# A change to a kernel

A Trainium2 kernel in raw Bass. Each change is traced through the code before it is run; then its result is given, and at the end why.

## The inputs

From the reference program:

~~~python
kernel_name = 'mk_xattn_seq_d2_seqx_r8_3ed397'
~~~

The reference program's inputs, by name, type and shape:

~~~text
x: float32 [8, 256, 160]
ctx_768: float32 [8, 1601, 96]
L0_xattn_w_q: float32 [160, 160]
L0_xattn_w_k: float32 [160, 96]
L0_xattn_w_v: float32 [160, 96]
L0_xattn_w_k_dis: float32 [160, 96]
L0_xattn_w_v_dis: float32 [160, 96]
L0_xattn_w_gate: float32 [1, 96]
L0_xattn_b_gate: float32 [1]
L0_xattn_anat_gate_logit: float32 []
L0_xattn_dis_gate_logit: float32 []
L0_xattn_w_out: float32 [160, 160]
L0_xattn_b_out: float32 [160]
L1_xattn_Wq: float32 [160, 160]
L1_xattn_Wk: float32 [96, 160]
L1_xattn_Wv: float32 [96, 160]
L1_xattn_Wq_ca: float32 [4, 160]
L1_xattn_Wk_ca: float32 [96, 160]
L1_xattn_Wv_ca: float32 [96, 160]
L1_xattn_Wout: float32 [160, 160]
L1_xattn_b_out: float32 [160]
~~~

## The kernel

This version passes the check below. Parts that the changes do not touch are left out, as marked.

~~~python
import numpy as np
import concourse.bass as bass
from concourse import mybir
from contextlib import ExitStack
B, S, D, C, NKEY, NCA = 8, 256, 160, 96, 1597, 4
NCTX = NKEY + NCA
P = 128
QT = S // P
H0, D0, T0 = 20, 8, 16
HA = P // D0
HB = H0 - HA
H1, D1 = 8, 20
G, HG = 2, 4
PAD = 32
KT = -(-NKEY // P)
LAST = NKEY - (KT - 1) * P
CH = 400
# ... lines 18 to 23 stand in the diff
NP = 4
PARTS_K = (0, 0, 0, 1, 1, 2)
PARTS_Q = (0, 1, 2, 0, 1, 0)
TERMS = len(PARTS_K)
KR = TERMS * D1
# ... lines 29 to 35 stand in the diff
def offsets(table):
    at, out = 0, {}
    for name, n in table.items():
        out[name] = (at, at + n)
        at += n
# ... lines 41 to 53 stand in the diff
PREP_LINKS = 9
RATE_LINKS = 9
KSTORES = 7
KQ_LINKS = 9
class Batch:
    def __init__(self, i, c):
        self.i, self.c, self.par = i, c, c % 2
    @property
    def n(self):
        return 2 * self.i + self.c
    @property
    def half(self):
        return self.i + self.c // 2
def wait(eng, sem, value):
    if not (isinstance(value, int) and value <= 0):
        eng.wait_ge(sem, value)
def steps(eng, step):
# ... lines 71 to 74 left out
    with eng.Fori(0, 2) as i:
        for c in (1, 2):
            step(Batch(i, c + 2), Batch(i, c + 1), Batch(i, c), Batch(i, c - 1))
    step(one(7), one(6), one(5), one(4))
# ... lines 79 to 85 stand in the diff
    SC1 = float(D1) ** -0.5
    ctx = ExitStack()
    with ctx:
        def sb(name, shape, dt=fp32):
            return ctx.enter_context(nc.sbuf_tensor(name, shape, dt))
        def sem(name):
            return ctx.enter_context(nc.semaphore(name))
        wp = sb("wp", [P, N128])
        wc = sb("wc", [C, N96])
        def W(name, rows=P):
            return wp[0:rows, O128[name][0]:O128[name][1]]
        def Wc(name, rows=C):
            return wc[0:rows, O96[name][0]:O96[name][1]]
        cT = [sb(f"cT{p}", [C, NCTX]) for p in range(2)]
        can = [sb(f"can{p}", [NCA, C]) for p in range(2)]
        sev = sb("sev", [C, 1])
# ... lines 102 to 111 left out
        e0 = sb("e0", [P, QT, 2 * H0 * T0])
# ... lines 113 to 115 left out
        z0a = sb("z0a", [P, S])
        z0b = sb("z0b", [HB * D0, S])
        hT = [sb(f"hT{p}", [P, G, S]) for p in range(2)]
        hn = [sb(f"hn{p}", [P, QT, G * P]) for p in range(2)]
        res = [sb(f"res{p}", [P, QT, D]) for p in range(2)]
        qs = e0[0:SPLIT_A, 0, 0:2 * S]
        qsp = sb("qsp", [SPLIT_A, 3, 2 * S], bf16)
        kr = sb("kr", [P, 2, CH])
        qr = kr[0:SPLIT_A, :, :].rearrange("p a n -> p (a n)")[:, 0:2 * S]
        kspa = sb("kspa", [SPLIT_A, 3, KW], bf16)
        kspb = sb("kspb", [P, 3, 2, CH], bf16)
        ka = [sb(f"ka{p}", [KR + 3, H1, KW], bf16) for p in range(2)]
        qa = [sb(f"qa{p}", [KR + 3, H1, S], bf16) for p in range(2)]
        mx = sb("mx", [P, H1 * QT, NCH])
# ... lines 130 to 133 left out
        pr = sb("pr", [P, NP, HALF * S])
        k2b = sb("k2b", [P, G, HG, NCA])
# ... lines 136 to 145 stand in the diff
        m2 = sb("m2", [NC2, H1])
        d2 = sb("d2", [NC2, H1])
        p2e = sb("p2e", [H1 * NCA, S])
        zc = [sb(f"zc{p}", [P, G, S]) for p in range(2)]
        us = sb("us", [P, G, S])
        rb = sb("rb", [P, G, S])
        o1 = rb[:, :, :].rearrange("p g s -> p (g s)")[:, 0:QT * D]
        bank = [ctx.enter_context(nc.psum_tensor(f"bank{n}", [P, 512], fp32)) for n in range(8)]
        U, SX, M0, M1 = bank[3], bank[4:6], bank[6], bank[7]
        kscr = nc.dram_tensor("kscr", (2, 3, D, KW), bf16).ap()
        qscr = nc.dram_tensor("qscr", (2, 3, D, S), bf16).ap()
        mscr = nc.dram_tensor("mscr", (G, 3, HG * QT, P), bf16).ap()
        w_loaded = sem("w_loaded")
        in_loaded = [sem(f"in_loaded{p}") for p in range(2)]
        ones_loaded = sem("ones_loaded")
        consts = sem("consts")
        m0_full, m0_read = sem("m0_full"), sem("m0_read")
        m1_full, m1_read = sem("m1_full"), sem("m1_read")
        fin_full, fin_read = sem("fin_full"), sem("fin_read")
        sev_ready = sem("sev_ready")
        gz_ready, gz_exp = sem("gz_ready"), sem("gz_exp")
        prep_chain = sem("prep_chain")
        rate_chain = sem("rate_chain")
        split_chain = sem("split_chain")
# ... lines 170 to 176 stand in the diff
        kq_loaded = [[sem(f"kq_loaded{p}{g}") for g in range(G)] for p in range(2)]
        sx_full, sx_read = sem("sx_full"), sem("sx_read")
        msp_ready = sem("msp_ready")
        mscr_done = sem("mscr_done")
        m_loaded = [sem(f"m_loaded{g}") for g in range(G)]
        st_full, exp_done, pv_done = sem("st_full"), sem("exp_done"), sem("pv_done")
        caqb_ready, cm_ready = sem("caqb_ready"), sem("cm_ready")
        cden_ready, pc_ready = sem("cden_ready"), sem("pc_ready")
        s2_exp, p2_ready = sem("s2_exp"), sem("p2_ready")
        res_ready = sem("res_ready")
        u_read, z1_ready = sem("u_read"), sem("z1_ready")
        out_stored = sem("out_stored")
        passed = sem("passed")
        prep_no = lambda b, name: NPREP * b.n + PREP.index(name) + 1
# ... lines 191 to 197 stand in the diff
            return bank[(k + b.par) % ST]
        def last_use(b, k):
# ... lines 200 to 202 left out
        def on_its_own(eng):
            eng.sem_inc(passed, 1)
# ... lines 205 to 263 stand in the diff
        def _(pe):
            def mm(o, lhs, rhs, start=True, stop=True):
                return nc.tensor.matmul(o, lhs, rhs, start=start, stop=stop)
# ... lines 267 to 271 left out
            def prep_piece(b, name):
                p, at = b.par, PREP.index(name)
                wait(pe, m0_read, NPREP * b.n + at)
# ... lines 275 to 281 stand in the diff
                        t = cT[p][:, tok[s]]
                        mm(M0[:, s * T0:(s + 1) * T0], wk[s][:, 0:P], t)
# ... lines 284 to 317 left out
                            last = nc.tensor.transpose(M0[:, o:o + P], e0[:, t, c * P:(c + 1) * P], W("ident"))
# ... lines 319 to 324 left out
                elif name == "h":
                    for g in range(G):
                        o = M0[:, g * S:(g + 1) * S]
                        mm(o, W("wo0a")[:, g * P:(g + 1) * P], z0a[:, :], True, False)
# ... lines 329 to 337 stand in the diff
                        for g in range(G):
                            last = mm(M0[0:SPLIT_A, u * S:(u + 1) * S], w[:, g, u * SPLIT_A:(u + 1) * SPLIT_A],
                                      hT[p][:, g, :], g == 0, g == G - 1)
                last.then_inc(m0_full, 1)
            def rate_piece(b, name):
# ... lines 343 to 355 left out
                elif name == "caq":
                    for g in range(G):
                        last = mm(M1[:, g * NC2:(g + 1) * NC2], Wc("wqca", NCA)[:, g * P:(g + 1) * P],
                                  can[p][:, :])
# ... lines 360 to 381 stand in the diff
                        for a in range(G):
                            last = mm(M1[:, g * NC2:(g + 1) * NC2], w[:, a, g, :], c1T[:, a, :],
# ... lines 384 to 399 left out
                    last = nc.tensor.transpose(M1[0:n, 0:P], nm[:, g * n:(g + 1) * n], W("ident"))
# ... lines 401 to 422 left out
            def values(b, k):
                p = b.par
                g, t, u = unit(k)
                if k % (UNITS // G) == 0:
                    if g == 0:
                        pe.wait_ge(m1_read, rate_no(b, "v4"))
                    wait(pe, u_read, G * b.n + g)
                pe.wait_ge(exp_done, UNITS * b.n + k + 1)
                rows = P if t < KT - 1 else LAST
                if rows < P:
                    on_its_own(pe)
                for j in range(HALF):
                    q = HALF * u + j
                    last = mm(U[PAD * q:PAD * (q + 1), g * S:(g + 1) * S], v[p][0:rows, t, g * HG + q, :],
                              pr[0:rows, k % NP, j * S:(j + 1) * S], t == 0, t == KT - 1)
                last.then_inc(pv_done, 1)
# ... lines 439 to 442 left out
            def project(b):
# ... lines 444 to 449 left out
                last.then_inc(fin_full, 1)
            def step(prep, rate, att, fin):
# ... lines 452 to 482 stand in the diff
            def f(o, i, func=ACT.Copy, **kw):
                return nc.scalar.activation(o, i, func, **kw)
            def prep_piece(b, name):
# ... lines 486 to 497 left out
                elif name in ("t0", "t1", "t2"):
# ... lines 499 to 501 left out
                    f(pT0[:, 2 * n:2 * n + w, :].rearrange("p a s -> p (a s)"), M0[:, 0:w * S]).then_inc(m0_read, 1)
                elif name == "z":
# ... lines 504 to 509 stand in the diff
                    f(qs, M0[0:SPLIT_A, :], scale=SC1).then_inc(m0_read, 1)
            def rate_piece(b, name):
                p = b.par
                if name[0] == "v":
# ... lines 514 to 518 left out
                    f(v[p][0:rows, t0:t1, :, 0:D1],
                      M1[0:rows, 0:(t1 - t0) * D].rearrange("p (t h d) -> p t h d", h=H1, d=D1))\
                        .then_inc(m1_read, 1)
                elif name == "caq":
                    act.wait_ge(m1_full, rate_no(b, name))
                    wait(act, caqb_ready, b.n)
# ... lines 525 to 540 stand in the diff
                elif name == "c2":
                    act.wait_ge(m1_full, rate_no(b, name))
                    f(c2T[:, :, :].rearrange("p g c -> p (g c)"), M1[:, 0:G * NC2], scale=SC1).then_inc(m1_read, 1)
# ... lines 544 to 546 left out
                elif name == "zc":
                    act.wait_ge(m1_full, rate_no(b, name))
                    wait(act, z1_ready, G * (b.n - 1))
                    f(zc[p][:, :, :].rearrange("p g s -> p (g s)"), M1[:, :]).then_inc(m1_read, 1)
            def copy_u(b, g):
                act.wait_ge(pv_done, UNITS * b.n + (g + 1) * (UNITS // G))
# ... lines 553 to 584 stand in the diff
        def _(dve):
            dve.wait_ge(w_loaded, 32)
            mult, add, sub = ALU.mult, ALU.add, ALU.subtract
            def tt(o, a, b, op):
                return nc.vector.tensor_tensor(o, a, b, op)
            def prep_piece(b, name):
# ... lines 591 to 612 left out
                elif name[0] == "k":
                    full()
                    n = int(name[-1])
                    at = KEYS.index(name)
                    dve.wait_ge(k1_ready, len(KEYS) * b.n + at + 1)
                    wait(dve, ksp_ready, len(KEYS) * b.n + at - 1)
                    wait(dve, qsp_ready, b.n)
                    first = kspa[:, 0, n * CH:(n + 1) * CH] if len(name) == 2 else kspb[:, 0, n, :]
                    rows = SPLIT_A if len(name) == 2 else P
                    tt(kr[0:rows, at % 2, :], M0[0:rows, 0:CH], first, sub).then_inc(m0_read, 1)
                elif name in ("s0", "s1", "s2"):
                    full()
                    wait(dve, qsp_ready, b.n)
# ... lines 626 to 640 left out
                elif name == "h":
                    full()
                    for g in range(G):
                        last = nc.vector.scalar_tensor_tensor(out=hT[p][:, g, :], in0=M0[:, g * S:(g + 1) * S],
# ... lines 645 to 655 stand in the diff
                base = RATE_LINKS * b.n
                if name == "ca":
                    full()
                    for g in range(G):
                        tt(k2b[:, g], M1[:, g * NCA:(g + 1) * NCA].unsqueeze(1).broadcast_to([P, HG, NCA]),
                           W("mask_h").unsqueeze(2).broadcast_to([P, HG, NCA]), mult)
                    tt(v2b[:, :], M1[0:H1 * NCA, S:2 * S], W("mask_v2", H1 * NCA), mult).then_inc(m1_read, 1)
# ... lines 663 to 669 stand in the diff
                    s = M1[0:NC2, 0:H1 * NCA].rearrange("p (h t) -> p h t", h=H1)
                    nc.vector.reduce_max(m2[:, :], s, AX.X).then_inc(rate_chain, 1)
                    dve.wait_ge(rate_chain, base + 4)
                    tt(p2[:, :, :], s, m2[:, :].unsqueeze(2).broadcast_to([NC2, H1, NCA]), sub).then_inc(m1_read, 1)
                elif name in ("m0", "m1"):
                    g = int(name[1])
                    full()
                    wait(dve, mscr_done, 16 * (G * b.n + g))
                    at = base + (1, 7)[g]
                    m = M1[0:HG * QT, 0:P]
                    nc.vector.tensor_copy(msp[:, 0, :], m).then_inc(rate_chain, 1)
                    dve.wait_ge(rate_chain, at + 1)
                    tt(mr[:, :], m, msp[:, 0, :], sub).then_inc(m1_read, 1)
                    dve.wait_ge(m1_read, rate_no(b, name))
                    nc.vector.tensor_copy(msp[:, 1, :], mr[:, :]).then_inc(rate_chain, 1)
                    dve.wait_ge(rate_chain, at + 2)
                    tt(msp[:, 2, :], mr[:, :], msp[:, 1, :], sub).then_inc(msp_ready, 1)
            def group_max(b, g):
                n = HG * QT
                dve.wait_ge(sx_read, NMAX * b.n + (g + 1) * n * NCH)
# ... lines 690 to 712 stand in the diff
                        dve.wait_ge(prep_chain, PREP_LINKS * prep.n + 8)
                        nc.vector.reciprocal(d0[:, :, :], d0[:, :, :]).then_inc(prep_chain, 1)
                        dve.wait_ge(prep_chain, PREP_LINKS * prep.n + 9)
                        for s in range(2):
# ... lines 717 to 732 stand in the diff
                        nc.vector.reduce_sum(d2[:, :], p2[:, :, :], AX.X).then_inc(rate_chain, 1)
                        dve.wait_ge(rate_chain, base + 1)
                        nc.vector.reciprocal(d2[:, :], d2[:, :]).then_inc(rate_chain, 1)
# ... lines 736 to 751 stand in the diff
            def tt(o, a, b, op):
                return nc.gpsimd.tensor_tensor(o, a, b, op)
            nc.gpsimd.memset(kspa[0:3, 0, :], 1.0).then_inc(consts, 1)
# ... lines 755 to 758 left out
            def split(b, name):
# ... lines 760 to 763 left out
                else:
                    rows, parts = P, [kspb[:, a, n, :] for a in range(3)]
                pool.wait_ge(m0_read, prep_no(b, name))
                on_its_own(pool)
                nc.gpsimd.tensor_copy(parts[1], kr[0:rows, at % 2, :]).then_inc(split_chain, 1)
                pool.wait_ge(split_chain, KQ_LINKS * b.n + at + 1)
                tt(parts[2], kr[0:rows, at % 2, :], parts[1], ALU.subtract).then_inc(ksp_ready, 1)
            def split_queries(b):
                at = KQ_LINKS * b.n + len(KEYS)
                pool.wait_ge(m0_read, prep_no(b, "q1"))
                wait(pool, qscr_done, 32 * b.n)
                on_its_own(pool)
                nc.gpsimd.tensor_copy(qsp[:, 0, :], qs).then_inc(split_chain, 1)
                pool.wait_ge(split_chain, at + 1)
                tt(qr, qs, qsp[:, 0, :], ALU.subtract).then_inc(split_chain, 1)
                pool.wait_ge(split_chain, at + 2)
                on_its_own(pool)
                nc.gpsimd.tensor_copy(qsp[:, 1, :], qr).then_inc(split_chain, 1)
                pool.wait_ge(split_chain, at + 3)
                tt(qsp[:, 2, :], qr, qsp[:, 1, :], ALU.subtract).then_inc(qsp_ready, 1)
            def load_maxima(b, g):
                pool.wait_ge(msp_ready, G * b.n + g + 1)
                wait(pool, m_loaded[g], 16 * b.n)
                on_its_own(pool)
# ... lines 788 to 792 left out
            def normalise(b, g):
                pool.wait_ge(fin_read, 3 * b.n + g + 1)
                tt(us[:, g, :], us[:, g, :], rb[:, g, :], ALU.mult).then_inc(z_chain, 1)
# ... lines 796 to 831 stand in the diff
                            last = tt(res[rate.par][:, t, :].rearrange("p (h d) -> p h d", d=D1),
# ... lines 833 to 851 stand in the diff
            steps(pool, step)
def kernel(x, ctx_768, L0_xattn_w_q, L0_xattn_w_k, L0_xattn_w_v, L0_xattn_w_k_dis, L0_xattn_w_v_dis,
# ... lines 854 to 858 left out
    def cols(a):
        a = np.asarray(a)
        out = np.zeros((*a.shape[:-1], G, HG, PAD), a.dtype)
        out[..., :D1] = a.reshape(*a.shape[:-1], G, HG, D1)
        return out.reshape(*a.shape[:-1], G * P)
# ... lines 864 to 874 left out
    wo0 = cols(np.asarray(L0_xattn_w_out).T)
# ... lines 876 to 882 stand in the diff
        mask_h=same(r // PAD, np.arange(HG)), mask_v=same(r // T0, np.arange(64) // D0),
        mask_v4=same(r % 64 // T0, np.arange(32) // D0),
        logits=np.stack([np.broadcast_to(np.asarray(a).reshape(()), (P,)) for a in (
            L0_xattn_b_gate, L0_xattn_anat_gate_logit, L0_xattn_dis_gate_logit)], 1),
        wq0=rows(np.asarray(L0_xattn_w_q).T), wo0a=wo0[:P], wo0b=wo0[P:],
        wq1=np.concatenate([wq1, np.zeros((P, G, 2 * SPLIT_A - D), np.float32)], 2),
        wqpp=cols(wq1), wo1=rows(L1_xattn_Wout),
        mask_v2=same(np.arange(H1 * NCA) // NCA, np.arange(G * P) // PAD))
    w128 = table(P, W128, O128, items)
# ... lines 892 to 898 left out
    w96 = table(C, W96, O96, items)
    xp = cols(x)
# ... lines 901 to 907 stand in the diff
    nc = bacc.Bacc("TRN2", target_bir_lowering=False, num_devices=1)
# ... lines 909 to 913 left out
~~~

## The check

Each version is built for the chip and then run in the instruction-level simulator with its race detector on. The run must end, and the outputs must be finite and agree with the reference within bounds. A version can fail by a data race, a semaphore race, a deadlock, NaN or inf, wrong values, a read of memory that it has not written, or a refusal by the build. The simulator fills memory that was never written with NaN and refuses most reads of bytes that still belong to an earlier tile.

## Change 1, to the kernel above

~~~diff
--- before.py
+++ after.py
@@ -18,6 +18,7 @@
 NCH = 4
 KW = CH * NCH
 NC2 = 96
+CT = H1 * NC2 // P
 HALF = 2
 UNITS = G * KT * (HG // HALF)
 ST = 3
@@ -29,7 +30,7 @@
 SPLIT_A = 6 * D1
 SPLIT_B = D - SPLIT_A
 W128 = dict(ident=128, spread=128, mask_a=HA, mask_b=HB, mask_h=HG, mask_v=64, mask_v4=32, b0p=G,
-            b0n=G * P, b1n=D, logits=3, wq0=G * D, wo0a=G * P, wo0b=G * P, wq1=G * 2 * SPLIT_A,
+            b1n=D, logits=3, wq0=G * D, wo0a=G * P, wo0b=G * P, wq1=G * 2 * SPLIT_A,
             wqpp=G * G * P, wo1=G * D, mask_v2=G * P)
 W96 = dict(wk0=D, wkd0=D, wv0=D, wvd0=D, wg=1, repeat=S, wk1=SPLIT_A + 64, wv1=D, wkca=G * P,
            wvca=G * P, wqca=G * P)
@@ -41,13 +42,16 @@
     return out, at
 O128, N128 = offsets(W128)
 O96, N96 = offsets(W96)
-PREP = ["small", "k0", "q0", "k1", "s0", "k2", "s1", "k3", "s2", "kb0", "kb1", "t0", "t1", "t2",
-        "z", "h", "hn", "q1"]
-PREP_SLOT = {2 * n: name for n, name in enumerate(PREP)}
-RATE_SLOT = {1: "v0", 3: "v1", 5: "v2", 7: "v3", 9: "v4", 11: "ca", 13: "caq", 15: "cs0",
-             17: "cs1", 19: "cs2", 21: "cs3", 27: "m0", 31: "ct0", 33: "ct1", 35: "ct2", 37: "ct3",
-             39: "c1", 41: "c2", 43: "sc", 47: "pe", 49: "zc", 52: "m1"}
+PREP_SLOT = {0: "small", 2: "q0", 4: "s0", 6: "s1", 8: "s2", 10: "k0", 12: "k1", 14: "k2",
+             16: "t0", 18: "t1", 20: "t2", 22: "z", 25: "h", 28: "q1", 30: "k3", 32: "kb0",
+             34: "kb1", 37: "hn"}
+PREP = [PREP_SLOT[n] for n in sorted(PREP_SLOT)]
+RATE_SLOT = {2: "ca", 4: "caq", 8: "v0", 10: "cs0", 12: "cs1", 16: "cs2", 18: "v1", 20: "v2",
+             24: "ct0", 26: "ct1", 28: "m0", 30: "ct2", 32: "c1", 34: "v3", 36: "c2", 40: "v4",
+             42: "sc", 46: "pe", 48: "zc", 51: "m1"}
 RATE = [RATE_SLOT[n] for n in sorted(RATE_SLOT)]
+DEN1, OUT, DEN0 = 6, 14, 38
+MAX_SLOTS = 47
 NRATE, NPREP = len(RATE), len(PREP)
 KEYS = ["k0", "k1", "k2", "k3", "kb0", "kb1"]
 NMAX = H1 * QT * NCH
@@ -79,7 +83,7 @@
     step(None, one(7), one(6), one(5))
     step(None, None, one(7), one(6))
     step(None, None, None, one(7))
-def program(nc, x_t, x_n, ctx_t, ca_n, w128, w96, out):
+def program(nc, x_t, ctx_t, ca_n, w128, w96, out):
     fp32, bf16 = mybir.dt.float32, mybir.dt.bfloat16
     ALU, ACT, AX = mybir.AluOpType, mybir.ActivationFunctionType, mybir.AxisListType
     SC0 = 1.0 / float(np.sqrt(D0))
@@ -136,10 +140,10 @@
         v2b = sb("v2b", [H1 * NCA, G * P])
         caq = sb("caq", [P, G, NC2])
         caqb = sb("caqb", [P, G, HG, NC2])
-        cm = sb("cm", [NC2, H1])
-        cden = sb("cden", [NC2, H1])
-        pc = sb("pc", [NC2, H1, S])
-        pcT = sb("pcT", [P, H1, QT, NC2])
+        cm = sb("cm", [P, CT])
+        cden = sb("cden", [P, CT])
+        pc = sb("pc", [P, CT, S])
+        pcT = sb("pcT", [P, QT, CT * P])
         c1T = sb("c1T", [P, G, NC2])
         c2T = sb("c2T", [P, G, NC2])
         p2 = sb("p2", [NC2, H1, NCA])
@@ -170,7 +174,6 @@
         z_chain = sem("z_chain")
         e0_exp, w0_ready, p0_ready = sem("e0_exp"), sem("w0_ready"), sem("p0_ready")
         tok0_ready, tok2_ready = sem("tok0_ready"), sem("tok2_ready")
-        xb_ready = sem("xb_ready")
         k1_ready = sem("k1_ready")
         ksp_ready, qsp_ready = sem("ksp_ready"), sem("qsp_ready")
         kscr_done, qscr_done = sem("kscr_done"), sem("qscr_done")
@@ -191,7 +194,7 @@
         rate_no = lambda b, name: NRATE * b.n + RATE.index(name) + 1
         def chunks_of(k):
             return [(n // (QT * NCH), n // NCH % QT, n % NCH, n)
-                    for n in range(k * NMAX // UNITS, (k + 1) * NMAX // UNITS)]
+                    for n in range(NMAX) if n * MAX_SLOTS // NMAX == k]
         def unit(k):
             return k // (KT * 2), k // 2 % KT, k % 2
         def st_bank(b, k):
@@ -205,59 +208,68 @@
         block = ctx.enter_context(nc.Block())
         @block.sync
         def _(sp):
+            def load_inputs(b):
+                p = b.par
+                sp.dma_start(cT[p][:, :], ctx_t[bass.ds(b.n, 1)].rearrange("a c n -> (a c) n"))\
+                  .then_inc(in_loaded[p], 16)
+                sp.dma_start(hT[p][:, :, :], x_t[bass.ds(b.n, 1)].rearrange("a p g s -> (a p) g s"))\
+                  .then_inc(in_loaded[p], 16)
+                sp.dma_start(can[p][:, :], ca_n[bass.ds(b.n, 1)].rearrange("a t c -> (a t) c"))\
+                  .then_inc(in_loaded[p], 16)
+            load_inputs(Batch(0, 0))
             sp.dma_start(wc[:, :], w96).then_inc(w_loaded, 16)
             sp.dma_start(wp[:, :], w128).then_inc(w_loaded, 16)
             sp.wait_ge(consts, 1)
             for p in range(2):
                 sp.dma_start(ka[p][KR:KR + 3, :, :], kspa[0:3, 0:1, :].broadcast_to([3, H1, KW]))\
                   .then_inc(ones_loaded, 16)
-            def load_parts(b, g):
-                sp.wait_ge(kscr_done, 16 * KSTORES * (b.n + 1))
-                on_its_own(sp)
-                sp.wait_ge(qscr_done, 16 * 2 * (b.n + 1))
-                on_its_own(sp)
+            def load_parts(b, g, stack, scr, parts):
                 wait(sp, st_full, UNITS * (b.n - 2) + (g + 1) * (UNITS // G))
                 on_its_own(sp)
                 for t in range(TERMS):
-                    for stack, scr, parts in ((ka, kscr, PARTS_K), (qa, qscr, PARTS_Q)):
-                        src = scr[b.par, parts[t]].rearrange("(g h d) n -> g d h n", g=G, h=HG)[g]
-                        sp.dma_start(stack[b.par][t * D1:(t + 1) * D1, g * HG:(g + 1) * HG, :], src)\
-                          .then_inc(kq_loaded[b.par][g], 16)
+                    src = scr[b.par, parts[t]].rearrange("(g h d) n -> g d h n", g=G, h=HG)[g]
+                    sp.dma_start(stack[b.par][t * D1:(t + 1) * D1, g * HG:(g + 1) * HG, :], src)\
+                      .then_inc(kq_loaded[b.par][g], 16)
             def step(prep, rate, att, fin):
-                if prep:
-                    p = prep.par
-                    wait(sp, m1_full, NRATE * (prep.n - 2) + RATE.index("c1") + 1)
-                    on_its_own(sp)
-                    wait(sp, res_ready, prep.n - 1)
-                    on_its_own(sp)
-                    sp.dma_start(cT[p][:, :], ctx_t[bass.ds(prep.n, 1)].rearrange("a c n -> (a c) n")).then_inc(in_loaded[p], 16)
-                    sp.dma_start(hT[p][:, :, :], x_t[bass.ds(prep.n, 1)].rearrange("a p g s -> (a p) g s")).then_inc(in_loaded[p], 16)
-                    sp.dma_start(hn[p][:, :, :], x_n[bass.ds(prep.n, 1)].rearrange("a p q d -> (a p) q d")).then_inc(in_loaded[p], 16)
-                    sp.dma_start(can[p][:, :], ca_n[bass.ds(prep.n, 1)].rearrange("a t c -> (a t) c")).then_inc(in_loaded[p], 16)
                 if rate:
-                    load_parts(rate, 1)
+                    load_parts(rate, 1, qa, qscr, PARTS_Q)
+                    load_parts(rate, 1, ka, kscr, PARTS_K)
                 if fin:
                     sp.wait_ge(fin_read, 3 * (fin.n + 1))
                     on_its_own(sp)
-                    sp.dma_start(out[bass.ds(fin.n, 1)].rearrange("a (t q) d -> q (a t) d", q=P), o1.rearrange("p (t d) -> p t d", t=QT))\
-                      .then_inc(out_stored, 16)
+                    sp.dma_start(out[bass.ds(fin.n, 1)].rearrange("a (t q) d -> q (a t) d", q=P),
+                                 o1.rearrange("p (t d) -> p t d", t=QT)).then_inc(out_stored, 16)
                 if prep:
                     wait(sp, kq_loaded[prep.par][1], 16 * 2 * TERMS * prep.half)
                     on_its_own(sp)
-                    sp.wait_ge(ksp_ready, 6 * (prep.n + 1))
-                    on_its_own(sp)
-                    dst = kscr[prep.par].rearrange("a r n -> r a n")
-                    sp.dma_start(dst[0:SPLIT_A], kspa[:, :, :]).then_inc(kscr_done, 16)
-                    for u in range(2):
-                        for a in range(3):
-                            sp.dma_start(kscr[prep.par, a, SPLIT_A:D].rearrange("r (c u n) -> u r c n", c=2, u=2)[u],
-                                         kspb[64 * u:64 * u + SPLIT_B, a, :, :]).then_inc(kscr_done, 16)
                     sp.wait_ge(qsp_ready, prep.n + 1)
                     on_its_own(sp)
                     dst = qscr[prep.par].rearrange("a r n -> r a n")
                     sp.dma_start(dst[0:SPLIT_A], qsp[:, :, 0:S]).then_inc(qscr_done, 16)
                     sp.dma_start(dst[SPLIT_A:D], qsp[0:SPLIT_B, :, S:2 * S]).then_inc(qscr_done, 16)
-                    load_parts(prep, 0)
+                    sp.wait_ge(qscr_done, 32 * (prep.n + 1))
+                    on_its_own(sp)
+                    load_parts(prep, 0, qa, qscr, PARTS_Q)
+                    sp.wait_ge(ksp_ready, len(KEYS) * prep.n + NCH)
+                    on_its_own(sp)
+                    sp.dma_start(kscr[prep.par].rearrange("a r n -> r a n")[0:SPLIT_A], kspa[:, :, :])\
+                      .then_inc(kscr_done, 16)
+                    sp.wait_ge(ksp_ready, len(KEYS) * (prep.n + 1))
+                    on_its_own(sp)
+                    for u in range(2):
+                        for a in range(3):
+                            dst = kscr[prep.par, a, SPLIT_A:D].rearrange("r (c u n) -> u r c n", c=2, u=2)[u]
+                            sp.dma_start(dst, kspb[64 * u:64 * u + SPLIT_B, a, :, :]).then_inc(kscr_done, 16)
+                    sp.wait_ge(kscr_done, 16 * KSTORES * (prep.n + 1))
+                    on_its_own(sp)
+                    load_parts(prep, 0, ka, kscr, PARTS_K)
+                    if not (isinstance(prep.n, int) and prep.n in (0, B - 1)):
+                        sp.wait_ge(m1_full, rate_no(rate, "v4"))
+                        on_its_own(sp)
+                        sp.wait_ge(res_ready, rate.n + 1)
+                        on_its_own(sp)
+                        load_inputs(Batch(prep.i, prep.c + 1))
+            load_inputs(Batch(0, 1))
             steps(sp, step)
             sp.wait_ge(out_stored, 16 * B)
         @block.tensor
@@ -275,7 +287,7 @@
                 wk = [Wc("wk0"), Wc("wkd0")]
                 wv = [Wc("wv0"), Wc("wvd0")]
                 if name == "small":
-                    pe.wait_ge(in_loaded[p], 64 * (b.half + 1))
+                    pe.wait_ge(in_loaded[p], 48 * (b.half + 1))
                     pe.wait_ge(tok0_ready, b.n + 1)
                     for s in range(2):
                         r8 = tok0[:, s, :, :].rearrange("p h k -> p (h k)")
@@ -329,9 +341,9 @@
                         last = mm(o, W("wo0b", 32)[:, g * P:(g + 1) * P], z0b[:, :], False, True)
                 elif name == "hn":
                     for t in range(QT):
-                        o = M0[:, t * G * P:(t + 1) * G * P]
-                        mm(o, z0a[:, t * P:(t + 1) * P], W("wo0a"), True, False)
-                        last = mm(o, z0b[:, t * P:(t + 1) * P], W("wo0b", 32), False, True)
+                        for g in range(G):
+                            last = nc.tensor.transpose(M0[:, (t * G + g) * P:(t * G + g + 1) * P],
+                                                       hT[p][:, g, t * P:(t + 1) * P], W("ident"))
                 elif name == "q1":
                     w = W("wq1").rearrange("p (g d) -> p g d", g=G)
                     for u in range(2):
@@ -360,22 +372,24 @@
                 elif name[:2] == "cs":
                     pe.wait_ge(caqb_ready, b.n + 1)
                     for u in range(2):
-                        h = 2 * int(name[2]) + u
-                        last = mm(M1[0:NC2, u * S:(u + 1) * S], caqb[:, h // HG, h % HG, :],
-                                  hT[p][:, h // HG, :])
+                        g, m = divmod(2 * int(name[2]) + u, CT // G)
+                        last = mm(M1[:, u * S:(u + 1) * S],
+                                  caqb[:, g].rearrange("p h c -> p (h c)")[:, m * P:(m + 1) * P],
+                                  hT[p][:, g, :])
                 elif name[:2] == "ct":
                     pe.wait_ge(pc_ready, b.n + 1)
                     for n in range(4):
-                        h, t = 2 * int(name[2]) + n // 2, n % 2
-                        last = nc.tensor.transpose(M1[:, n * NC2:(n + 1) * NC2], pc[:, h, t * P:(t + 1) * P],
-                                                   W("ident", NC2)[:, 0:NC2])
+                        m, t = 2 * int(name[2]) + n // 2, n % 2
+                        last = nc.tensor.transpose(M1[:, n * P:(n + 1) * P], pc[:, m, t * P:(t + 1) * P],
+                                                   W("ident"))
                 elif name == "c1":
                     for g in range(G):
                         for t in range(QT):
                             for j in range(HG):
                                 last = mm(M1[PAD * j:PAD * (j + 1), g * NC2:(g + 1) * NC2],
                                           hn[p][:, t, g * P + PAD * j:g * P + PAD * (j + 1)],
-                                          pcT[:, g * HG + j, t, :], t == 0, t == QT - 1)
+                                          pcT[:, t, (g * HG + j) * NC2:(g * HG + j + 1) * NC2],
+                                          t == 0, t == QT - 1)
                 elif name == "c2":
                     w = W("wqpp").rearrange("p (a g d) -> p a g d", a=G, g=G)
                     for g in range(G):
@@ -452,31 +466,31 @@
                 for k in range(UNITS):
                     if att:
                         scores(att, k)
-                        if k:
-                            values(att, k - 1)
+                        if k % 2 and k > 2:
+                            values(att, k - 3)
+                            values(att, k - 2)
                     if rate:
                         max_scores(rate, k)
                     if prep and k in PREP_SLOT:
                         prep_piece(prep, PREP_SLOT[k])
                     if rate and k in RATE_SLOT:
-                        if k in (5, 9) and fin:
-                            pe.wait_ge(fin_read, 3 * fin.n + (2 if k == 5 else 3))
-                        if k == 31 and att:
+                        if fin and k > DEN1:
+                            pe.wait_ge(fin_read, 3 * fin.n + (2 if k < OUT else 3))
+                        if att and k > DEN0:
                             pe.wait_ge(fin_read, 3 * att.n + 1)
                         rate_piece(rate, RATE_SLOT[k])
-                    if k == 3 and fin:
-                        pe.wait_ge(m1_read, rate_no(rate, "v1") if rate else NRATE * B)
+                    if fin and k in (DEN1, OUT) or att and k == DEN0:
+                        before = RATE[sum(n < k for n in RATE_SLOT) - 1]
+                        pe.wait_ge(m1_read, rate_no(rate, before) if rate else NRATE * B)
+                    if fin and k == DEN1:
                         denominators(fin, 1)
-                    if k == 7 and fin:
-                        pe.wait_ge(m1_read, rate_no(rate, "v3") if rate else NRATE * B)
+                    if fin and k == OUT:
                         project(fin)
-                    if k == 29 and att:
-                        pe.wait_ge(m1_read, rate_no(rate, "m0") if rate else NRATE * B)
+                    if att and k == DEN0:
                         denominators(att, 0)
                 if att:
+                    values(att, UNITS - 2)
                     values(att, UNITS - 1)
-                if rate:
-                    rate_piece(rate, "m1")
             steps(pe, step)
         @block.scalar
         def _(act):
@@ -504,6 +518,9 @@
                     act.wait_ge(m0_full, prep_no(b, name))
                     f(z0a[:, :], M0[:, 0:S])
                     f(z0b[:, :], M0[0:32, S:2 * S]).then_inc(m0_read, 1)
+                elif name == "hn":
+                    act.wait_ge(m0_full, prep_no(b, name))
+                    f(hn[b.par][:, :, :].rearrange("p t d -> p (t d)"), M0[:, :]).then_inc(m0_read, 1)
                 elif name == "q1":
                     act.wait_ge(m0_full, prep_no(b, name))
                     wait(act, qsp_ready, b.n)
@@ -525,16 +542,17 @@
                     f(caq[:, :, :].rearrange("p g c -> p (g c)"), M1[:, 0:G * NC2], scale=SC1).then_inc(m1_read, 1)
                 elif name[:2] == "cs":
                     n = int(name[2])
-                    act.wait_ge(cm_ready, 4 * b.n + n + 1)
+                    act.wait_ge(cm_ready, CT // 2 * b.n + n + 1)
                     for u in range(2):
                         h = 2 * n + u
-                        last = f(pc[:, h, :], M1[0:NC2, u * S:(u + 1) * S], ACT.Exp, bias=cm[:, h:h + 1],
+                        last = f(pc[:, h, :], M1[:, u * S:(u + 1) * S], ACT.Exp, bias=cm[:, h:h + 1],
                                  accum_out=cden[:, h:h + 1])
                     last.then_inc(m1_read, 1)
                 elif name[:2] == "ct":
                     act.wait_ge(m1_full, rate_no(b, name))
                     n = int(name[2])
-                    f(pcT[:, 2 * n:2 * n + 2, :, :].rearrange("p h t c -> p (h t c)"), M1[:, 0:4 * NC2]).then_inc(m1_read, 1)
+                    f(pcT[:, :, 2 * n * P:(2 * n + 2) * P].rearrange("p t (u c) -> p u t c", u=2),
+                      M1[:, :].rearrange("p (u t c) -> p u t c", u=2, t=QT)).then_inc(m1_read, 1)
                 elif name == "c1":
                     act.wait_ge(m1_full, rate_no(b, name))
                     f(c1T[:, :, :].rearrange("p g c -> p (g c)"), M1[:, 0:G * NC2]).then_inc(m1_read, 1)
@@ -553,32 +571,32 @@
                 wait(act, fin_full, 3 * b.n)
                 f(us[:, g, :], U[:, g * S:(g + 1) * S]).then_inc(u_read, 1)
             def step(prep, rate, att, fin):
-                for k in range(UNITS + 1):
-                    if k == 0 and fin:
-                        copy_u(fin, 1)
-                    if att and k < UNITS:
-                        act.wait_ge(st_full, UNITS * att.n + k + 1)
-                        wait(act, pv_done, UNITS * att.n + k - NP + 1)
-                        g, t, u = unit(k)
-                        rows = P if t < KT - 1 else LAST
-                        f(pr[0:rows, k % NP, :], st_bank(att, k)[0:rows, :], ACT.Exp).then_inc(exp_done, 1)
+                if fin:
+                    copy_u(fin, 1)
+                for n in range(UNITS + 1):
+                    k = n - 1
                     if prep and k in PREP_SLOT:
                         prep_piece(prep, PREP_SLOT[k])
-                    if prep and k == 3:
+                    if prep and k == 1:
                         act.wait_ge(gz_ready, prep.n + 1)
                         f(gate[:, :], gz[:, :], ACT.Exp).then_inc(gz_exp, 1)
-                    if prep and PREP_SLOT.get(k) == "s2":
+                    if prep and k == 9:
                         act.wait_ge(m0_read, prep_no(prep, "s2"))
-                        f(e0[:, :, :].rearrange("p t n -> p (t n)"), e0[:, :, :].rearrange("p t n -> p (t n)"),
-                          ACT.Exp).then_inc(e0_exp, 1)
+                        e = e0[:, :, :].rearrange("p t n -> p (t n)")
+                        f(e, e, ACT.Exp).then_inc(e0_exp, 1)
                     if rate and k in RATE_SLOT:
                         rate_piece(rate, RATE_SLOT[k])
-                    if rate and k == 44:
+                    if rate and k == 43:
                         act.wait_ge(m1_read, rate_no(rate, "sc"))
-                        f(p2[:, :, :].rearrange("p h t -> p (h t)"), p2[:, :, :].rearrange("p h t -> p (h t)"),
-                          ACT.Exp).then_inc(s2_exp, 1)
-                    if k == 27 and att:
+                        e = p2[:, :, :].rearrange("p h t -> p (h t)")
+                        f(e, e, ACT.Exp).then_inc(s2_exp, 1)
+                    if att and k == 27:
                         copy_u(att, 0)
+                    if att and n < UNITS:
+                        act.wait_ge(st_full, UNITS * att.n + n + 1)
+                        wait(act, pv_done, UNITS * att.n + n - NP + 1)
+                        rows = P if unit(n)[1] < KT - 1 else LAST
+                        f(pr[0:rows, n % NP, :], st_bank(att, n)[0:rows, :], ACT.Exp).then_inc(exp_done, 1)
             act.wait_ge(ones_loaded, 32)
             steps(act, step)
         @block.vector
@@ -645,11 +663,6 @@
                                                               scalar=W("b0p")[:, g:g + 1], in1=hT[p][:, g, :],
                                                               op0=add, op1=add)
                     last.then_inc(m0_read, 1)
-                elif name == "hn":
-                    full()
-                    dve.wait_ge(xb_ready, b.n + 1)
-                    tt(hn[p][:, :, :].rearrange("p t d -> p (t d)"), M0[:, :],
-                       hn[p][:, :, :].rearrange("p t d -> p (t d)"), add).then_inc(m0_read, 1)
             def rate_piece(b, name):
                 p = b.par
                 full = lambda: dve.wait_ge(m1_full, rate_no(b, name))
@@ -663,7 +676,7 @@
                 elif name[:2] == "cs":
                     full()
                     n = int(name[2])
-                    nc.vector.tensor_reduce(cm[:, 2 * n:2 * n + 2], M1[0:NC2, :].rearrange("p (h s) -> p h s", h=2),
+                    nc.vector.tensor_reduce(cm[:, 2 * n:2 * n + 2], M1[:, :].rearrange("p (h s) -> p h s", h=2),
                                             AX.X, ALU.max, negate=True).then_inc(cm_ready, 1)
                 elif name == "sc":
                     full()
@@ -690,23 +703,19 @@
                 nc.vector.tensor_reduce(nm[:, g * n:(g + 1) * n], mx[:, g * n:(g + 1) * n, :], AX.X, ALU.max,
                                         negate=True).then_inc(rate_chain, 1)
             def step(prep, rate, att, fin):
-                for k in range(UNITS + 1):
-                    if prep and k == 0:
-                        dve.wait_ge(in_loaded[prep.par], 64 * (prep.half + 1))
-                        nc.vector.reduce_sum(sev[:, :], cT[prep.par][:, 0:T0], AX.X).then_inc(sev_ready, 1)
-                    if rate and k < UNITS:
-                        for h, t, c, n in chunks_of(k):
-                            dve.wait_ge(sx_full, NMAX * rate.n + n + 1)
-                            w = min(CH, NKEY - c * CH)
-                            nc.vector.reduce_max(mx[:, h * QT + t, c:c + 1], SX[n % 2][:, 0:w], AX.X).then_inc(sx_read, 1)
+                if prep:
+                    dve.wait_ge(in_loaded[prep.par], 48 * (prep.half + 1))
+                    nc.vector.reduce_sum(sev[:, :], cT[prep.par][:, 0:T0], AX.X).then_inc(sev_ready, 1)
+                for slot in range(UNITS + 1):
+                    k = slot - 1
                     if prep and k in PREP_SLOT:
                         prep_piece(prep, PREP_SLOT[k])
-                    if prep and k == 4:
+                    if prep and k == 2:
                         dve.wait_ge(gz_exp, prep.n + 1)
                         nc.vector.tensor_scalar_add(gate[:, :], gate[:, :], 1.0).then_inc(prep_chain, 1)
                         dve.wait_ge(prep_chain, PREP_LINKS * prep.n + 3)
                         nc.vector.reciprocal(gate[:, :], gate[:, :]).then_inc(prep_chain, 1)
-                    if prep and k == 20:
+                    if prep and k == 10:
                         dve.wait_ge(e0_exp, prep.n + 1)
                         nc.vector.reduce_sum(d0[:, :, :], e0[:, :, :].rearrange("p t (g k) -> p t g k", k=T0), AX.X)\
                             .then_inc(prep_chain, 1)
@@ -717,16 +726,16 @@
                             for o, n in ((s * HA, HA), (2 * HA + s * HB, HB)):
                                 nc.vector.tensor_scalar(d0[:, :, o:o + n], d0[:, :, o:o + n],
                                                         gate[:, s:s + 1], None, mult).then_inc(w0_ready, 1)
-                    if rate and k == 26:
+                    if rate and k == 24:
                         group_max(rate, 0)
-                    if rate and k == UNITS:
+                    if rate and k == 48:
                         group_max(rate, 1)
                     if rate and k in RATE_SLOT:
                         rate_piece(rate, RATE_SLOT[k])
-                    if rate and k == 22:
-                        dve.wait_ge(m1_read, rate_no(rate, "cs3"))
+                    if rate and k == 18:
+                        dve.wait_ge(m1_read, rate_no(rate, "cs2"))
                         nc.vector.reciprocal(cm[:, :], cden[:, :]).then_inc(cden_ready, 1)
-                    if rate and k == 45:
+                    if rate and k == 44:
                         base = RATE_LINKS * rate.n + 4
                         dve.wait_ge(s2_exp, rate.n + 1)
                         dve.wait_ge(m1_read, rate_no(rate, "sc"))
@@ -736,16 +745,22 @@
                         dve.wait_ge(rate_chain, base + 2)
                         tt(p2[:, :, :], p2[:, :, :], d2[:, :].unsqueeze(2).broadcast_to([NC2, H1, NCA]), mult)\
                             .then_inc(p2_ready, 1)
-                    for b, g, at in ((fin, 1, 3), (att, 0, 29)):
+                    for b, g, at in ((fin, 1, DEN1), (att, 0, DEN0)):
                         if b and k == at:
                             dve.wait_ge(fin_full, 3 * b.n + g + 1)
                             wait(dve, out_stored, 16 * b.n)
                             nc.vector.reciprocal(rb[:, g, :], M1[:, 0:S]).then_inc(fin_read, 1)
-                    if fin and k == 7:
+                    if fin and k == OUT:
                         dve.wait_ge(fin_full, 3 * fin.n + 3)
                         dve.wait_ge(res_ready, fin.n + 1)
                         tt(o1, M1[:, 0:QT * D],
                            res[fin.par][:, :, :].rearrange("p t d -> p (t d)"), add).then_inc(fin_read, 1)
+                    if rate:
+                        for h, t, c, n in chunks_of(slot):
+                            dve.wait_ge(sx_full, NMAX * rate.n + n + 1)
+                            w = min(CH, NKEY - c * CH)
+                            nc.vector.reduce_max(mx[:, h * QT + t, c:c + 1], SX[n % 2][:, 0:w], AX.X)\
+                                .then_inc(sx_read, 1)
             steps(dve, step)
         @block.gpsimd
         def _(pool):
@@ -796,36 +811,33 @@
                 pool.wait_ge(z_chain, G * b.n + g + 1)
                 tt(us[:, g, :], us[:, g, :], zc[b.par][:, g, :], ALU.add).then_inc(z1_ready, 1)
             def step(prep, rate, att, fin):
-                for k in range(UNITS + 1):
-                    if prep and k == 0:
-                        pool.wait_ge(in_loaded[prep.par], 64 * (prep.half + 1))
+                for slot in range(UNITS + 1):
+                    k = slot - 1
+                    if prep and slot == 0:
+                        pool.wait_ge(in_loaded[prep.par], 48 * (prep.half + 1))
                         wait(pool, m0_full, NPREP * (prep.n - 1) + 1)
                         on_its_own(pool)
                         for s, t in enumerate((T0, 0)):
                             last = nc.gpsimd.tensor_copy(
                                 tok0[:, s], cT[prep.par][:, t:t + T0].unsqueeze(1).broadcast_to([C, 8, T0]))
                         last.then_inc(tok0_ready, 1)
-                    if rate and k == 2:
+                    if rate and slot == 0:
                         wait(pool, m1_full, NRATE * (rate.n - 1) + RATE.index("ca") + 1)
                         on_its_own(pool)
                         nc.gpsimd.tensor_copy(tok2[:, :, :], cT[rate.par][:, NKEY:NCTX].unsqueeze(1)
                                               .broadcast_to([C, H1, NCA])).then_inc(tok2_ready, 1)
-                    if fin and k == 4:
+                    if fin and k == DEN1 + 1:
                         normalise(fin, 1)
-                    if prep and k == 5:
-                        pool.wait_ge(in_loaded[prep.par], 64 * (prep.half + 1))
-                        tt(hn[prep.par][:, :, :], hn[prep.par][:, :, :],
-                           W("b0n").unsqueeze(1).broadcast_to([P, QT, G * P]), ALU.add).then_inc(xb_ready, 1)
                     if prep and PREP_SLOT.get(k) in KEYS:
                         split(prep, PREP_SLOT[k])
-                    if prep and k == 21:
+                    if prep and k == 11:
                         pool.wait_ge(w0_ready, 4 * (prep.n + 1))
                         e = e0[:, :, :].rearrange("p t (g k) -> p t g k", k=T0)
                         tt(e, e, d0[:, :, :].unsqueeze(3).broadcast_to([P, QT, 2 * H0, T0]), ALU.mult)\
                             .then_inc(p0_ready, 1)
-                    if prep and k == PREP.index("q1") * 2:
+                    if prep and PREP_SLOT.get(k) == "q1":
                         split_queries(prep)
-                    if rate and k == 11:
+                    if rate and k == 16:
                         pool.wait_ge(m0_read, prep_no(rate, "hn"))
                         wait(pool, fin_read, 3 * (rate.n - 1))
                         for t in range(QT):
@@ -833,19 +845,19 @@
                                       hn[rate.par][:, t, :].rearrange("p (h d) -> p h d", d=PAD)[:, :, 0:D1],
                                       W("b1n").rearrange("p (h d) -> p h d", d=D1), ALU.add)
                         last.then_inc(res_ready, 1)
-                    if rate and k == 14:
+                    if rate and k == 5:
                         pool.wait_ge(m1_read, rate_no(rate, "caq"))
                         for g in range(G):
                             last = tt(caqb[:, g], caq[:, g, :].unsqueeze(1).broadcast_to([P, HG, NC2]),
                                       W("mask_h").unsqueeze(2).broadcast_to([P, HG, NC2]), ALU.mult)
                         last.then_inc(caqb_ready, 1)
-                    if rate and k == 23:
+                    if rate and k == 19:
                         pool.wait_ge(cden_ready, rate.n + 1)
-                        tt(pc[:, :, :], pc[:, :, :], cm[:, :].unsqueeze(2).broadcast_to([NC2, H1, S]), ALU.mult)\
+                        tt(pc[:, :, :], pc[:, :, :], cm[:, :].unsqueeze(2).broadcast_to([P, CT, S]), ALU.mult)\
                             .then_inc(pc_ready, 1)
-                    if rate and k == 28:
+                    if rate and k == 29:
                         load_maxima(rate, 0)
-                    if att and k == 30:
+                    if att and k == DEN0 + 1:
                         normalise(att, 0)
                 if rate:
                     load_maxima(rate, 1)
@@ -876,7 +888,7 @@
     wq1 = rows(L1_xattn_Wq)
     all_rows = lambda a: np.broadcast_to(np.asarray(a), (P, np.size(a)))
     items = dict(
-        ident=np.eye(P), b0p=cols(L0_xattn_b_out).reshape(G, P).T, b0n=all_rows(cols(L0_xattn_b_out)),
+        ident=np.eye(P), b0p=cols(L0_xattn_b_out).reshape(G, P).T,
         b1n=all_rows(L1_xattn_b_out),
         spread=(r[:, None] % PAD == D1) & same(r // PAD, r // PAD),
         mask_a=same(r // D0, np.arange(HA)), mask_b=same(r[:HB * D0] // D0, np.arange(HB)),
@@ -901,7 +913,6 @@
     c = np.asarray(ctx_768)
     arrays = {
         "x_t": xp.reshape(B, S, G, P).transpose(0, 3, 2, 1),
-        "x_n": xp.reshape(B, QT, P, G * P).transpose(0, 2, 1, 3),
         "ctx_t": c.transpose(0, 2, 1), "ca_n": c[:, NKEY:], "w128": w128, "w96": w96,
     }
     arrays = {n: np.ascontiguousarray(a) for n, a in arrays.items()}
~~~

### Trace

1. The diff, in order.
 - Constants: new `CT = H1 * NC2 // P` = 768 // 128 = 6. `b0n` leaves W128. `PREP_SLOT` and `RATE_SLOT` get new orders, and `PREP` and `RATE` follow by slot. New `DEN1, OUT, DEN0 = 6, 14, 38` and `MAX_SLOTS = 47`.
 - `program` loses `x_n`.
 - `cm`, `cden`, `pc`, `pcT` change shape to [128, 6], [128, 6], [128, 6, 256] and [128, 2, 768].
 - `xb_ready` goes, and `chunks_of` is respread.
 - SP: inputs are prefetched, with 48 instead of 64 per parity, and loads and stores are split into q and k parts.
 - PE: `hn` becomes four transposes of hT, `cs`/`ct`/`c1` are packed, values lag by up to three units, and M1 waits are rebuilt around DEN1, OUT and DEN0.
 - ACT: evacuates `hn`, and exp is issued at the end of each trip. `cs` and `ct` shapes follow.
 - DVE and Pool: `k = slot - 1`, actions move, and `b0n` addition is removed.
 - Host: `x_n` and `b0n` are removed.

2. Counts. UNITS = 2*13*2 = 52 and NMAX = 64. `PREP` is now small, q0, s0, s1, s2, k0, k1, k2, t0, t1, t2, z, h, q1, k3, kb0, kb1, hn: 18 names, the same set as before. `RATE` has 20 entries against 22, because three `cs` and three `ct` replace four each. `KEYS` is unchanged and its members still occur in the order k0, k1, k2, k3, kb0, kb1.

3. Max chunks: does every one get a slot? `n * 47 // 64` gives 0 for n = 0, 22 for n = 31 and 46 for n = 63. DVE runs `group_max(rate, 0)` at k = 24 (slot 25), after the chunks of slots up to 24, so chunk 31 has been read. `group_max(rate, 1)` at k = 48 comes after slot 46. Closed.

4. Space and packed shapes. `pc` is 6*256*4 = 6144 bytes per partition against 8192; `pcT` stays at 6144; w128 shrinks. `cs` writes `M1[:, u*S:(u+1)*S]`, 512 fp32, one bank. In `cs`, `divmod(2*n+u, 3)` covers g = 0, 1 and m = 0..2, each 128 wide in 4*96 = 384 columns. Column (g*4+j)*96 in `pcT` matches g*384 + j*96. Each `ct` has four 128-column transposes, 512 columns, and the ACT view splits (u t c) in the same order. All fit.

5. The `hn` source. PE transposes hT at slot 37. hT is completed by DVE at `h` (slot 25), whose `m0_read` is covered because the PE waits for `NPREP * b.n + at` with at = 17. The ACT output is 512 columns into `hn`, and `res` reads it behind `pool.wait_ge(m0_read, prep_no(rate, "hn"))`. The bias `b0n` is already inside hT through `b0p`. Closed.

6. M1 around the extra users. At DEN1 = 6, two names have slots below 6, so `before` is RATE[1] = caq. At OUT = 14, five names lie below, giving cs1. At DEN0 = 38, fifteen lie below, giving c2. Later rate pieces wait for fin_read 3*fin.n+2, then +3, and 3*att.n+1. Each handover is fenced.

7. Values lag. At k = 3 the PE issues values 0 and 1, at 5 values 2 and 3, at 51 values 48 and 49, and 50 and 51 follow the loop. ACT's exp n waits for pv_done n-3: exp 4 needs value 0, issued at k = 3, and exp 7 needs value 3, issued at k = 5. No cycle.

8. Input prefetch. Batch 0 and batch 1 go to different parities before the steps. Later, in the step of prep n = 1..6, batch n+1 overwrites the parity of n-1 after `m1_full` of v4 and `res_ready`. v4 is at slot 40, later than c1 at 32 and caq at 4. in_loaded is 48 per batch per parity and `prep.half + 1` scales it. `cs` and `hn` reads of hT precede v4 in PE order. Closed.

9. The order of the key pieces and q1 has changed: q1 was last and now stands at slot 28, with k3, kb0 and kb1 at 30, 32 and 34. Does Pool's chain still count right? The key split does
 `nc.gpsimd.tensor_copy(parts[1], kr[0:rows, at % 2, :]).then_inc(split_chain, 1)` then `pool.wait_ge(split_chain, KQ_LINKS * b.n + at + 1)`.
 The query split does
 `at = KQ_LINKS * b.n + len(KEYS)`, a copy with `then_inc(split_chain, 1)`, then `pool.wait_ge(split_chain, at + 1)`.
 By hand for batch 0 on Pool: k = 10 copies for k0, count 1, wait 1. k = 12, count 2, wait 2. k = 14, count 3, wait 3. At k = 28, `PREP_SLOT.get(k) == "q1"` calls `split_queries`: the copy into `qsp[:, 0, :]` raises the count to 4, and the wait asks for 0 + 6 + 1 = 7.

10. Who could supply the missing 3? The printed increments of `split_chain` are one per key and three per query split, 6 + 3 = 9 = `KQ_LINKS`. That fixes the budget: a further increment in the left-out lines would have thrown off the passing version's `KQ_LINKS * b.n` bases. The remaining three key copies are at Pool's k = 30, 32 and 34, behind this wait in Pool's own stream. Pool therefore stops for good. In the old order all six keys preceded q1, so the count was 7 after the copy.

11. Do others end anyway? SP waits `qsp_ready, prep.n + 1` in the same step and never gets it. DVE at kb0 (at = 4) waits for `ksp_ready` 3, which k0 to k2 supply; at kb1 it needs 4, which comes only from k3's split. DVE stops there, then PE and ACT on m0_read. The run cannot end.

12. A second fault behind it: `qr` is columns 0:512 of `kr`, so it covers buffer 0 and 112 columns of buffer 1. DVE's k3 (at = 3, buffer 1) waits only for `qsp_ready` b.n and `ksp_ready` 6n + 2, not for this batch's query split, though Pool would be using `qr` then. That would be a data race if Pool went on. It does not: the `qr` write stands after the wait for 7, so it is never issued. k3's write meets k1's earlier read and write, covered by the ksp_ready wait.

13. `prep_chain` order: the gate links still precede s0 (slot 4), and the d0 links at k = 10 follow s2, as before. Part of those lines is left out, so only the printed order is claimed.

14. Weighing: the Pool wait for 7 with a count of 4 holds on every schedule and is met in the very first batch, before any attention work. The `kr`/`qr` overlap is latent behind it. The forecast is a hang on `split_chain` in `split_queries`.

Verdict before the run: it deadlocks (chance of passing: 3 in 100).

### Result

The version deadlocked.

~~~text
DeadlockException: Deadlock detected!
simulate(): machine quiescent with 37 timeline(s) still parked — deadlock:
  core 0 I-5181: parked on SemWait { wait: SyncWait { sync_type: semaphore, id: 105, ant_name: Some("m0_full"), wait_mode: sem_ge_imm, wait_value: Some(18), wait_reg: None }, receive_overhead_ns: 8 }
  core 0 I-599: parked on SemWait { wait: SyncWait { sync_type: semaphore, id: 106, ant_name: Some("m0_read"), wait_mode: sem_ge_imm, wait_value: Some(17), wait_reg: None }, receive_overhead_ns: 29 }
[cut]
~~~

## Trying a fix

Steps 9 to 11 found this fault. In the message, cut after two waits, `m0_full` 18 is ACT at `hn`, and `m0_read` 17 is PE awaiting DVE's `kb1`. Both counts must follow `PREP`; step 12's overlap needs DVE to wait too.

~~~diff
--- before.py
+++ after.py
@@ -635,5 +635,5 @@
                     dve.wait_ge(k1_ready, len(KEYS) * b.n + at + 1)
                     wait(dve, ksp_ready, len(KEYS) * b.n + at - 1)
-                    wait(dve, qsp_ready, b.n)
+                    wait(dve, qsp_ready, b.n + int(PREP.index("q1") < PREP.index(name)))
                     first = kspa[:, 0, n * CH:(n + 1) * CH] if len(name) == 2 else kspb[:, 0, n, :]
                     rows = SPLIT_A if len(name) == 2 else P
@@ -782,8 +782,9 @@
                 on_its_own(pool)
                 nc.gpsimd.tensor_copy(parts[1], kr[0:rows, at % 2, :]).then_inc(split_chain, 1)
-                pool.wait_ge(split_chain, KQ_LINKS * b.n + at + 1)
+                links = 3 * int(PREP.index("q1") < PREP.index(name))
+                pool.wait_ge(split_chain, KQ_LINKS * b.n + at + links + 1)
                 tt(parts[2], kr[0:rows, at % 2, :], parts[1], ALU.subtract).then_inc(ksp_ready, 1)
             def split_queries(b):
-                at = KQ_LINKS * b.n + len(KEYS)
+                at = KQ_LINKS * b.n + sum(PREP.index(key) < PREP.index("q1") for key in KEYS)
                 pool.wait_ge(m0_read, prep_no(b, "q1"))
                 wait(pool, qscr_done, 32 * b.n)
~~~

The query waits become 4, 5 and 6, and k3, kb0 and kb1 wait for 7, 8 and 9, so each batch still ends at 9. DVE now writes `kr` for k3 only after the query split has finished with `qr`. That split needs only earlier pieces, so no new cycle appears. No space is added. The main risk is a hidden fault in the re-slotted work or left-out lines that the first batch's hang concealed. Chance of passing: 77 in 100.

The patched version passed the check.

The passing run confirms the counts and ends without a race report; it was not run on a chip. The patch cures the stop and keeps the new piece order. The added `qsp_ready` wait, never tested alone, gives up overlapping DVE's subtraction for k3 with the query split; a buffer of its own for `qr` would avoid that, if SBUF has room for it. "needs only earlier pieces" is false: the split also has `wait(pool, qscr_done, 32 * b.n)`, which the stores of earlier batches meet, so it still closes no cycle.

## Why change 1 failed

The deciding rule is arithmetic in the code: a wait cannot be met by increments that stand behind it in its own stream. The old order protected these lines, with all six key pieces before q1. A chip would hang too, since the Trainium skill's page on debugging hangs names unsatisfiable semaphore waits as a cause; it was not run there.

The trace in hindsight. The forecast of a deadlock was right. Steps 9 and 10 decided it.

Step 11 is false in "then PE and ACT on m0_read": the PE waits on `m0_read`, but ACT waits on `m0_full` at "hn". Step 12 is false in "waits only for": k3 also has `full()` and `dve.wait_ge(k1_ready, len(KEYS) * b.n + at + 1)`. Neither alters the finding.

Step 12's overlap of `qr` with `kr` is real in the layout but was never reached in the failing run. The patched version keeps the shared bytes and orders them by the `qsp_ready` wait. Steps 10 and 13 rest partly on left-out lines; the stop and the later pass fit step 10's budget.

To carry over. When pieces sharing one counting semaphore are reordered, recount at each wait the increments that can arrive while it is still held, since a base such as `len(KEYS)` encodes the old order. Check buffers that alias under that order as well.
